# A change to a kernel

A Trainium2 kernel in Tile for eight cores. Each change is traced through the code before it is run; then its result is given, and at the end why.

## The inputs

From the reference program:

~~~python
kernel_name = 'mk_adj_preln_d1_adj_r2_b6136f'
_drawn_inputs = setup_float32
def setup_float32(seed: int=0):
    np.random.seed(seed)
    _w = jnp.asarray
    def _rec_inputs():
        import jax
        import jax.numpy as jnp
        _gk = jax.random.key(0)
        x = 0.0002141 + 1 * jax.random.normal(jax.random.fold_in(_gk, 1), (8192, 64), jnp.float32)
        _w = (1.0 + jnp.arange(8192, dtype=jnp.float32)) ** (-0.5)
        _w = _w / _w.mean()
        _pij = jnp.clip(0.000976562 * _w[:, None] * _w[None, :], 0.0, 1.0)
        _a = jax.random.uniform(jax.random.fold_in(_gk, 2), (8192, 8192)) < _pij
        _a = jnp.logical_or(_a, jnp.eye(8192, dtype=bool))
        _af = _a.astype(jnp.float32)
        _af = _af * jax.random.uniform(jax.random.fold_in(_gk, 3), (8192, 8192), jnp.float32, 0.05, 1)
        adj = _af
        return (x, adj)
    x, adj = _rec_inputs()
    def _L0_gnn_setup():
        import jax, jax.numpy as jnp
        import numpy as np
        N, D = (6144, 64)
        def _ggc(x, adj, W, wih, whh, bih, bhh):
            m = adj @ (x @ W)
            gi = m @ wih.T + bih
            gh = x @ whh.T + bhh
            i_r, i_z, i_n = jnp.split(gi, 3, axis=-1)
            h_r, h_z, h_n = jnp.split(gh, 3, axis=-1)
            r = jax.nn.sigmoid(i_r + h_r)
            z = jax.nn.sigmoid(i_z + h_z)
            n = jnp.tanh(i_n + r * h_n)
            return (1.0 - z) * n + z * x
        key = jax.random.key(0)
        ks = jax.random.split(key, 8)
        s = 1.0 / np.sqrt(D)
        return {'x': jax.random.normal(ks[0], (N, D), jnp.float32), 'adj': jax.random.uniform(ks[1], (N, N), jnp.float32), 'W1': jax.random.normal(ks[2], (D, D), jnp.float32) * s, 'wih1': jax.random.normal(ks[3], (3 * D, D), jnp.float32) * s, 'whh1': jax.random.normal(ks[4], (3 * D, D), jnp.float32) * s, 'bih1': jnp.zeros((3 * D,), jnp.float32), 'bhh1': jnp.zeros((3 * D,), jnp.float32), 'W2': jax.random.normal(ks[5], (D, D), jnp.float32) * s, 'wih2': jax.random.normal(ks[6], (3 * D, D), jnp.float32) * s, 'whh2': jax.random.normal(ks[7], (3 * D, D), jnp.float32) * s, 'bih2': jnp.zeros((3 * D,), jnp.float32), 'bhh2': jnp.zeros((3 * D,), jnp.float32)}
    _L0_gnn_all = _L0_gnn_setup()
    _L0_gnn_in = {k: v for k, v in _L0_gnn_all.items() if k in ('W1', 'wih1', 'whh1', 'bih1', 'bhh1', 'W2', 'wih2', 'whh2', 'bih2', 'bhh2')}
    del _L0_gnn_all
    return {'x': x, 'adj': adj, 'L0_gnn_W1': _L0_gnn_in['W1'], 'L0_gnn_wih1': _L0_gnn_in['wih1'], 'L0_gnn_whh1': _L0_gnn_in['whh1'], 'L0_gnn_bih1': _L0_gnn_in['bih1'], 'L0_gnn_bhh1': _L0_gnn_in['bhh1'], 'L0_gnn_W2': _L0_gnn_in['W2'], 'L0_gnn_wih2': _L0_gnn_in['wih2'], 'L0_gnn_whh2': _L0_gnn_in['whh2'], 'L0_gnn_bih2': _L0_gnn_in['bih2'], 'L0_gnn_bhh2': _L0_gnn_in['bhh2']}
def setup_float32(seed=0):
    import zlib
    import numpy as np
    out = dict(_drawn_inputs(seed))
    spreads = {'L0_gnn_bih1': (0.0, 0.328),
     'L0_gnn_bhh1': (0.0, 0.573),
     'L0_gnn_bih2': (0.0, 0.33),
     'L0_gnn_bhh2': (0.0, 0.543)}
    factors = {}
    for name, (base, spread) in spreads.items():
        noise = np.random.default_rng([zlib.crc32(name.encode()), seed]).standard_normal(out[name].shape)
        drawn = base * np.exp(spread * noise) if base else spread * noise
        out[name] = jnp.asarray(drawn.astype(out[name].dtype))
    for name, factor in factors.items():
        out[name] = (out[name] * factor).astype(out[name].dtype)
    return out
def setup_inputs():
    return {k: jnp.asarray(v).astype(jnp.bfloat16) for k, v in setup_float32(0).items()}
~~~

## The kernel

This version passes the check below.

~~~python
import numpy as np
import concourse.bass as bass
from concourse import mybir
from concourse.masks import make_identity
BF = mybir.dt.bfloat16
F32 = mybir.dt.float32
AF = mybir.ActivationFunctionType
ALU = mybir.AluOpType
AX = mybir.AxisListType
ET = mybir.EngineType
CORES = ("core_a", "core_b", "hbm")
def input_shard_spec():
    return {"x": (CORES, None), "adj": (CORES, None)}
PIECES = [(t, 0, 4) for t in range(6)] + [(t, g, 2) for t in (6, 7) for g in (0, 2)]
UNITS = {i: [(0, 2), (2, 4), (4, 6), (6, 8)] for i in range(10)}
for i in (0, 1):
    UNITS[i][1:2] = [(2, 3), (3, 4)]
for i in range(4):
    UNITS[i][-2:] = [(4, 5), (5, 6), (6, 7), (7, 8)]
for i in (4, 5):
    UNITS[i][-1:] = [(6, 7), (7, 8)]
def kernel(tc, ins, outs):
    nc = tc.nc
    pe, dve, act, pool, sp = nc.tensor, nc.vector, nc.scalar, nc.gpsimd, nc.sync
    x, adj, out = ins["x"], ins["adj"], outs[0]
    with (
        tc.sbuf_pool(name="big", bufs=1) as big,
        tc.sbuf_pool(name="stage", bufs=9) as stage,
        tc.sbuf_pool(name="work", bufs=2) as work,
        tc.psum_pool(name="acc", bufs=1) as accp,
        tc.psum_pool(name="ps1", bufs=2) as ps1,
        tc.psum_pool(name="ps4", bufs=2) as ps4,
        tc.psum_pool(name="psr", bufs=1) as psr,
    ):
        T = big.tile([128, 8, 32, 128], F32, name="T")
        Tb = T[:].rearrange("p t b c -> p (t b c)").bitcast(BF).rearrange("p (t b c two) -> p t b c two", t=8, b=32, two=2)
        V1g = [big.tile([128, 8, 4, 64], BF, name=f"V1g{t}") for t in range(2)]
        V2g = [big.tile([128, 2 * n, 64], BF, name=f"V2g{i}") for i, (_, _, n) in enumerate(PIECES)]
        yg = big.tile([128, 2, 8, 256], BF, name="yg")
        xt = big.tile([128, 4, 2, 64], BF, name="xt")
        xr = big.tile([128, 2, 256], BF, name="xr")
        h0c = big.tile([128, 512], BF, name="h0c")
        h0s = big.tile([128, 512], BF, name="h0s")
        h1c = big.tile([128, 512], BF, name="h1c")
        h1s = big.tile([128, 512], BF, name="h1s")
        idb = big.tile([128, 128], BF, name="idb")
        Wp = [big.tile([128, 2, 64], BF, name=f"Wp{l}") for l in range(2)]
        wraw = big.tile([64, 4, 3, 64], BF, name="wraw")
        wih = [big.tile([128, 3, 64], BF, name=f"wih{l}") for l in range(2)]
        whh = [big.tile([128, 3, 128], BF, name=f"whh{l}") for l in range(2)]
        braw = big.tile([12, 64], BF, name="braw")
        bT = big.tile([128, 12], F32, name="bT")
        bsum = big.tile([128, 2, 3], F32, name="bsum")
        L2 = [accp.tile([128, 512], F32, name=f"L2{h}") for h in range(2)]
        xd = [x[half * 512:half * 512 + 512, :].rearrange("(i p) d -> p i d", p=128) for half in range(2)]
        act.dma_start(out=xt[:, :, 0, :], in_=xd[0])
        act.dma_start(out=xt[:, :, 1, :], in_=xd[1])
        tiny = big.tile([128, 4], F32, name="tiny")
        pool.memset(tiny[:], 1.0)
        act.activation(tiny[:, 0:1], tiny[:, 1:2], AF.Sqrt)
        st = {}
        def load(t, g):
            s = stage.tile([128, 2048], BF, name="st")
            st[t, g] = s
            for q in range(4):
                sp.dma_start(out=s[32 * q:32 * q + 32, :],
                             in_=adj[128 * t + 32 * g:128 * t + 32 * g + 32, 2048 * q:2048 * q + 2048])
        def tr(t, g, lo=0, hi=32):
            while len(st) < min(32, 4 * t + g + 9):
                load(*divmod(len(st), 4))
            dve.transpose(T[:, t, lo:hi, 32 * g:32 * g + 32],
                          st[t, g][:].bitcast(F32).rearrange("p (h b r) -> p b h r", h=2, b=32)[:, lo:hi])
        def lw(m):
            pool.dma_start(out=wraw[:, m], in_=ins["L0_gnn_" + ["wih1", "whh1", "wih2", "whh2"][m]][:, :].rearrange("(g p) d -> p g d", g=3))
        def lb(m):
            pool.dma_start(out=braw[3 * m:3 * m + 3, :], in_=ins["L0_gnn_" + ["bih1", "bhh1", "bih2", "bhh2"][m]][:].rearrange("(g d) -> g d", g=3))
        def lW(l, half):
            (act if l == 0 else pool).dma_start(out=Wp[l][64 * half:64 * half + 64, half, :], in_=ins[f"L0_gnn_W{l + 1}"][:, :])
        lW(0, 0)
        lW(0, 1)
        while len(st) < 9:
            load(*divmod(len(st), 4))
        make_identity(nc, idb[:])
        for l in range(2):
            pool.memset(Wp[l][0:64, 1, :], 0.0)
            pool.memset(Wp[l][64:128, 0, :], 0.0)
            pool.memset(whh[l][:], 0.0)
        pool.memset(h1c[:], 0.0)
        pool.memset(h1s[:], 0.0)
        for m in range(2):
            lw(m)
        for m in range(4):
            lb(m)
        groups = [list(range(8))]
        with tc.collective(replica_groups=groups, shared_outs=[v[:] for v in V1g + V2g] + [yg[:]], sems=16) as cc, \
                tc.manual_schedule(engines={ET.PE, ET.DVE, ET.Activation, ET.Pool, ET.SP}):
            xg = xt[:].rearrange("p i h d -> p (i h) d")
            s1 = work.tile([128, 8], F32, name="s1")
            scr = T[:, 7].rearrange("p b c -> p (b c)")
            xc = scr[:, 0:512].rearrange("p (g d) -> p g d", d=64)
            sq = scr[:, 512:1024].rearrange("p (g d) -> p g d", d=64)
            sB = scr[:, 1024:1536].bitcast(BF)
            hb = sB[:, 0:512].rearrange("p (i f) -> p i f", i=4)
            dve.tensor_reduce(s1[:], xg, AX.X, ALU.add)
            dve.tensor_scalar(s1[:], s1[:], -1.0 / 64, None, ALU.mult)
            dve.tensor_tensor(xc, xg, s1[:].unsqueeze(2).to_broadcast([128, 8, 64]), ALU.add)
            dve.tensor_tensor(sq, xc, xc, ALU.mult)
            s2 = work.tile([128, 8], F32, name="s2")
            dve.tensor_reduce(s2[:], sq, AX.X, ALU.add)
            dve.tensor_scalar(s2[:], s2[:], 1.0 / 64, 1e-5, ALU.mult, ALU.add)
            act.activation(s2[:], s2[:], AF.Sqrt)
            act.activation(tiny[:, 2:3], tiny[:, 0:1], AF.Sigmoid)
            dve.reciprocal(s2[:], s2[:])
            dve.scalar_tensor_tensor(hb.rearrange("p i (h d) -> p (i h) d", h=2), xc, 0.0,
                                     s2[:].unsqueeze(2).to_broadcast([128, 8, 64]), ALU.max, ALU.mult)
            hT = ps1.tile([128, 512], BF, name="hT", tag="a")
            for i in range(4):
                pe.transpose(hT[:, 128 * i:128 * i + 128], hb[:, i, :], idb[:])
            act.copy(h0c[:].rearrange("d (ib par pr) -> d ib par pr", par=2, pr=16),
                     hT[:].rearrange("d (ib pr par) -> d ib par pr", par=2, pr=16))
            dve.tensor_copy(h0s[:], hT[:])
            v1p = ps1.tile([128, 8, 64], F32, name="v1p", tag="a")
            v1s = sB[:, 512:1024].rearrange("p (t f) -> p t f", t=8)
            for t in range(8):
                pe.matmul(v1p[:, t, :], lhsT=h0c[:, 128 * (t % 4):128 * (t % 4) + 128], rhs=Wp[0][:, t // 4, :], start=True, stop=True)
            for hh in range(2):
                act.copy(v1s[:, 4 * hh:4 * hh + 4, :], v1p[:, 4 * hh:4 * hh + 4, :])
            for k in range(2):
                inc = cc.remote_dma_broadcast_einops(V1g[k][:].rearrange("p b t f -> p (b t f)"), v1s[:, 4 * k:4 * k + 4, :].rearrange("p t f -> p (t f)"),
                                                     remote_sem=cc.sems[k], repeat="R (bp pr) f -> S (R pr) (bp f)", sizes=dict(pr=16))
                cc.wait_inc(cc.sems[k], inc, acquire=[V1g[k][:]])
            def prep(m):
                wp = psr.tile([128, 3, 64], BF, name="wp", tag="rz" if m % 2 else "vp")
                for g in range(3):
                    for half in range(2):
                        pe.transpose(wp[64 * half:64 * half + 64, g, :], wraw[:, m, g, :], idb[0:64, 0:64], tile_position=(0, 64 * half))
                if m % 2 == 0:
                    act.copy(wih[m // 2][:], wp[:])
                else:
                    for half in range(2):
                        hs = slice(64 * half, 64 * half + 64)
                        act.copy(whh[m // 2][hs, :, hs], wp[hs, :, :])
            prep(0)
            prep(1)
            bp = ps4.tile([128, 12], BF, name="bp", tag="hn")
            for half in range(2):
                pe.transpose(bp[64 * half:64 * half + 64, :], braw[:], idb[0:12, 0:12], tile_position=(0, 64 * half))
            act.copy(bT[:], bp[:])
            lW(1, 0)
            lW(1, 1)
            lw(2)
            lw(3)
            xrows = x[:, :].rearrange("(h k p j) d -> k h p (j d)", h=2, k=2, j=4)
            for k in range(2):
                for h in range(2):
                    for s in range(2):
                        pool.dma_start(out=xr[64 * s + 32 * h:64 * s + 32 * h + 32, k], in_=xrows[k, h, 32 * s:32 * s + 32])
            def biases():
                for l in range(2):
                    dve.tensor_tensor(bsum[:, l, 0:2], bT[:, 6 * l:6 * l + 2], bT[:, 6 * l + 3:6 * l + 5], ALU.add)
                dve.tensor_scalar(bsum[:, 0, 2:3], bsum[:, 0, 1:2], -1.0, None, ALU.mult)
            def bias(l, what, P):
                return {"r": bsum[P, l, 0:1], "z": bsum[P, l, 1:2], "nz": bsum[P, l, 2:3],
                        "in": bT[P, 6 * l + 2:6 * l + 3], "hn": bT[P, 6 * l + 5:6 * l + 6]}[what]
            S = {}
            def l1(i, lo, hi):
                t, b0, n = PIECES[i]
                if lo == 0:
                    S.setdefault(i, {})["acc"] = (ps1.tile([128, 32 * n], F32, name="l1acc", tag="a"))
                acc = S[i]["acc"]
                c = slice(32 * b0, 32 * b0 + 32 * n)
                for b in range(lo, hi):
                    for par in range(2):
                        pe.matmul(acc[64 * par:64 * par + 64, :], lhsT=V1g[b // 16][:, 2 * (b % 4) + par, (b // 4) % 4, :],
                                  rhs=Tb[:, t, b, c, par], start=b == 0, stop=b == 31, tile_position=(0, 64 * par))
            def ev(i):
                n = 32 * PIECES[i][2]
                S[i]["ms"] = ms = work.tile([128, n], BF, name="ms")
                act.copy(ms[:], S[i]["acc"][:])
            def geo(i):
                t, b0, n = PIECES[i]
                half = t // 4
                P = slice(64 * half, 64 * half + 64)
                c0 = 128 * (t % 4) + 32 * b0
                return half, P, c0, 32 * n
            spare = [None]
            def warm():
                pe.matmul(spare[0][:, 320:512], lhsT=idb[:], rhs=h0s[:, 0:192], start=True, stop=True, skip_group_check=True)
            def gh(i):
                half, P, c0, n = geo(i)
                RZ = psr.tile([128, 2, 128], F32, name="RZ", tag="rz")
                HN = ps4.tile([128, 512], F32, name="HN", tag="hn")
                spare[0] = HN
                kw = dict(tile_position=(0, 64 * half), skip_group_check=True)
                hh = h0s[:, c0:c0 + n]
                pe.matmul(RZ[P, 0, 0:n], lhsT=whh[0][:, 0, P], rhs=hh, start=True, stop=False, **kw)
                pe.matmul(RZ[P, 1, 0:n], lhsT=whh[0][:, 1, P], rhs=hh, start=False, stop=False, **kw)
                pe.matmul(HN[P, 0:n], lhsT=whh[0][:, 2, P], rhs=hh, start=True, stop=True, **kw)
                S.setdefault(i, {}).update(HN=HN, RZ=RZ)
            def gi(i):
                half, P, c0, n = geo(i)
                kw = dict(tile_position=(0, 64 * half), skip_group_check=True)
                RZ, HN, ms = S[i]["RZ"], S[i]["HN"], S[i]["ms"]
                pe.matmul(RZ[P, 0, 0:n], lhsT=wih[0][:, 0, :], rhs=ms[:], start=False, stop=True, **kw)
                pe.matmul(RZ[P, 1, 0:n], lhsT=wih[0][:, 1, :], rhs=ms[:], start=False, stop=True, **kw)
                pe.matmul(HN[P, 128:128 + n], lhsT=wih[0][:, 2, :], rhs=ms[:], start=False, stop=True, **kw)
            def sig(i):
                half, P, c0, n = geo(i)
                RZ = S[i]["RZ"]
                r = work.tile([128, 128], BF, name="r")
                z = work.tile([128, 128], BF, name="z")
                zc = work.tile([128, 128], BF, name="zc")
                act.activation(r[P, 0:n], RZ[P, 0, 0:n], AF.Sigmoid, bias=bias(0, "r", P))
                act.activation(z[P, 0:n], RZ[P, 1, 0:n], AF.Sigmoid, bias=bias(0, "z", P))
                if i >= 5:
                    act.activation(zc[P, 0:n], RZ[P, 1, 0:n], AF.Sigmoid, bias=bias(0, "nz", P), scale=-1.0)
                else:
                    pool.tensor_scalar(zc[P, 0:n], z[P, 0:n], -1.0, 1.0, ALU.mult, ALU.add)
                zh = work.tile([128, 128], F32, name="zh")
                pool.tensor_tensor(zh[P, 0:n], z[P, 0:n], h0s[P, c0:c0 + n], ALU.mult)
                S[i].update(r=r, zc=zc, zh=zh)
            def d1(i):
                half, P, c0, n = geo(i)
                s = S[i]
                HN = s["HN"]
                u = work.tile([128, 128], F32, name="u")
                dve.scalar_tensor_tensor(u[P, 0:n], HN[P, 0:n], bias(0, "hn", P), s["r"][P, 0:n], ALU.add, ALU.mult)
                dve.tensor_tensor(u[P, 0:n], u[P, 0:n], HN[P, 128:128 + n], ALU.add)
                s["u"] = u
            def th(i):
                half, P, c0, n = geo(i)
                s = S[i]
                u = s["u"]
                nn = work.tile([128, 128], BF, name="nn")
                act.activation(nn[P, 0:n], u[P, 0:n], AF.Tanh, bias=bias(0, "in", P))
                s["nn"] = nn
            def d2(i):
                half, P, c0, n = geo(i)
                s = S[i]
                nn = s["nn"]
                a = work.tile([128, 128], F32, name="a")
                s["a"] = a
                eng = dve
                eng.tensor_tensor(a[P, 0:n], nn[P, 0:n], s["zc"][P, 0:n], ALU.mult)
                eng.tensor_tensor(a[P, 0:n], a[P, 0:n], s["zh"][P, 0:n], ALU.add)
            def rl(i):
                half, P, c0, n = geo(i)
                a = S[i]["a"]
                act.activation(h1c[P, c0:c0 + n].rearrange("d (ib par pr) -> d ib par pr", par=2, pr=16),
                               a[P, 0:n].rearrange("d (ib pr par) -> d ib par pr", par=2, pr=16), AF.Relu)
                pool.tensor_scalar(h1s[P, c0:c0 + n], a[P, 0:n], 0.0, None, ALU.max)
            def v2(i):
                half, P, c0, n = geo(i)
                vp = psr.tile([128, 64], F32, name="vp", tag="vp")
                pe.matmul(vp[0:n, :], lhsT=h1c[:, c0:c0 + n], rhs=Wp[1][:, half, :], start=True, stop=True, skip_group_check=True)
                S[i]["vp"] = vp
            def snd(i):
                half, P, c0, n = geo(i)
                vp = S[i]["vp"]
                vs = work.tile([128, 64], BF, name="vs")
                act.copy(vs[0:n, :], vp[0:n, :])
                inc = cc.remote_dma_broadcast_einops(V2g[i][:].rearrange("p b f -> p (b f)"), vs[0:n, :], remote_sem=cc.sems[2 + i],
                                                     repeat="R (bp pr) f -> S (R pr) (bp f)", sizes=dict(pr=16))
                cc.wait_inc(cc.sems[2 + i], inc, acquire=[V2g[i][:]])
            started = set()
            def unit(t0, t1, i, bb):
                tp, b0, n = PIECES[i]
                k = t0 % 4 // 2
                c = 256 * (t0 // 4) + 128 * (t0 % 2)
                for par in range(2):
                    pe.matmul(L2[k][64 * par:64 * par + 64, c:c + 128 * (t1 - t0)],
                              lhsT=V2g[i][:, 2 * bb + par, :], rhs=Tb[:, t0:t1, 4 * tp + b0 + bb, :, par],
                              start=(k, par) not in started, stop=False, tile_position=(0, 64 * par), skip_group_check=True)
                    started.add((k, par))
            A = slice(0, 128)
            G2 = []
            R2 = [None, None]
            def gh2(k):
                c = slice(256 * k, 256 * k + 256)
                grz = psr.tile([128, 2, 256], F32, name="grz", tag="vp" if k else "rz")
                ghi = ps4.tile([128, 2, 256], F32, name="ghi", tag="hn")
                G2.append((grz, ghi))
                for gi, (gt, slot, stt) in enumerate(((grz, 0, True), (grz, 1, False), (ghi, 0, True))):
                    pe.matmul(gt[:, slot, :], lhsT=whh[1][:, gi, :], rhs=h1s[:, c], start=stt, stop=False, skip_group_check=True)
            def w2(k, a, b):
                return R2[k][0][:, a:b]
            def m2(k):
                R2[k] = (stage.tile([128, 2048], BF, name="st"), stage.tile([128, 2048], BF, name="st"))
                act.copy(R2[k][1][:, 0:512], L2[k][:])
            def gi2(k, gi):
                gt, slot = ((G2[k][0], 0), (G2[k][0], 1), (G2[k][1], 1))[gi]
                for half in range(2):
                    pe.matmul(gt[64 * half:64 * half + 64, slot, :], lhsT=wih[1][:, gi, :], rhs=R2[k][1][:, 256 * half:256 * half + 256],
                              start=False, stop=True, tile_position=(0, 64 * half), skip_group_check=True)
            PARTS = [(0, 0, 128), (0, 128, 128), (1, 0, 128), (1, 128, 128)]
            def v_(q, slot):
                k, lo, w = PARTS[q]
                return R2[k][0][:, 256 * slot + lo:256 * slot + lo + w]
            def u_(q):
                k, lo, w = PARTS[q]
                return R2[k][1][:].bitcast(F32)[:, 512 + lo:512 + lo + w]
            def g_(q, t, slot):
                k, lo, w = PARTS[q]
                return G2[k][t][:, slot, lo:lo + w]
            def r2(q):
                act.activation(v_(q, 0), g_(q, 0, 0), AF.Sigmoid, bias=bias(1, "r", A))
            def z2(q):
                act.activation(v_(q, 1), g_(q, 0, 1), AF.Sigmoid, bias=bias(1, "z", A))
            def zz(q):
                k, lo, w = PARTS[q]
                pool.tensor_scalar(v_(q, 2), v_(q, 1), -1.0, 1.0, ALU.mult, ALU.add)
                pool.tensor_tensor(v_(q, 3), v_(q, 1), h1s[:, 256 * k + lo:256 * k + lo + w], ALU.mult)
            def u2(q):
                dve.scalar_tensor_tensor(u_(q), g_(q, 1, 0), bias(1, "hn", A), v_(q, 0), ALU.add, ALU.mult)
                dve.tensor_tensor(u_(q), u_(q), g_(q, 1, 1), ALU.add)
            def t2(q):
                act.activation(v_(q, 4), u_(q), AF.Tanh, bias=bias(1, "in", A))
            def a2(q):
                dve.tensor_tensor(v_(q, 5), v_(q, 4), v_(q, 2), ALU.mult)
            Y = [None] * 4
            def y2(q, si):
                k, lo, w = PARTS[q]
                if si == 0:
                    Y[q] = ps1.tile([128, 4, 64], F32, name="Y", tag="a")
                src = v_(q, 3) if si == 0 else v_(q, 5)
                n = w // 4
                for j in range(4):
                    for h in range(2):
                        H = slice(64 * h, 64 * h + 64)
                        p = lo // 2 + n * h
                        pe.matmul(Y[q][p:p + n, j, :], lhsT=src[H].rearrange("p (c j) -> p j c", j=4)[:, j, :], rhs=idb[H, H],
                                  start=(j == 0 and si == 0), stop=si == 1, tile_position=(64 * h, p), skip_group_check=True)
            def out2(q):
                k, lo, w = PARTS[q]
                P = slice(lo // 2, lo // 2 + w // 2)
                ys = R2[k][0][P, 1536:1792]
                dve.scalar_tensor_tensor(ys, Y[q][P].rearrange("p j d -> p (j d)"), 0.0, xr[P, k, :], ALU.max, ALU.add)
                inc = cc.remote_dma_broadcast_einops(yg[P, k], ys, remote_sem=cc.sems[12 + q], repeat="R p f -> S p R f")
                cc.wait_inc(cc.sems[12 + q], inc, acquire=[yg[P, k]])
            spare[0] = ps4.tile([128, 512], F32, name="spare", tag="hn")
            tasks = {}
            def task(key, eng, dur, prio, deps, fn, release=0.0):
                tasks[key] = (eng, dur, prio, deps, fn, release)
            early = [10.1] * 5 + [16.5, 18.2, 20.5]
            for k in range(32):
                t, g = divmod(k, 4)
                at = early[k] if k < 8 else 22.2 + 1.67 * (k - 8)
                m = 2 if t >= 4 else 1
                for hf in range(m):
                    task(("tr", t, g, hf), "DVE", 0.6 if m == 2 else 1.14, (1 if k < 28 else -1, k, hf), [], lambda t=t, g=g, hf=hf, w=32 // m: tr(t, g, w * hf, w * hf + w), at)
                if m == 1:
                    task(("tr", t, g, 1), "none", 0.0, (0, 0), [(("tr", t, g, 0), 0)], lambda: None)
            task(("bias",), "DVE", 0.2, (0, 0), [], biases, 11.5)
            task(("prep",), "PE", 0.6, (4, 0), [], lambda: (prep(2), prep(3)), 26.0)
            for i, (t, b0, n) in enumerate(PIECES):
                ld = 0.27 * n if i < 7 else 0.2 * n + 0.1
                cuts = [0, 8, 16, 24, 32]
                rate = 1.02
                for c, (lo, hi) in enumerate(zip(cuts, cuts[1:])):
                    task(("l1", i, c), "PE", max(0.28, 0.133 * n) * rate, (2, i), [(("tr", t, b0 + n - 1, c // 2), 0.15)] + ([(("l1", i, c - 1), 0)] if c else []),
                         lambda i=i, lo=lo, hi=hi: l1(i, lo, hi), 14.0)
                task(("ev", i), "ACT", 0.16, (0, i), [(("l1", i, 3), 0.2)], lambda i=i: ev(i))
                task(("gh", i), "PE", 0.16, (1, i), [(("l1", i, 1), 0)] + ([(("d1", i - 2), 0.2)] if i > 1 else []) + ([(("sig", i - 1), 0.2)] if i else []), lambda i=i: gh(i))
                task(("gi", i), "PE", 0.16, (0, i), [(("ev", i), 0.18), (("gh", i), 0)], lambda i=i: gi(i))
                task(("sig", i), "ACT", 0.5 if i < 5 else 0.75 if i < 6 else 0.6, (0, i), [(("gi", i), 0.2), (("bias",), 0)], lambda i=i: sig(i))
                task(("d1", i), "DVE", 0.6 if i < 6 else 0.46, (0 if i < 9 else -1, i), [(("sig", i), 0.2 if i < 4 else -0.1 if i < 5 else -0.3)] + ([(("d2", 5), 0)] if i == 6 else []), lambda i=i: d1(i))
                task(("th", i), "ACT", 0.29, (0, i), [(("d1", i), 0.13)], lambda i=i: th(i))
                task(("d2", i), "DVE", 0.5, (0, i), [(("th", i), 0.13)], lambda i=i: d2(i))
                task(("rl", i), "ACT", 0.2, (0, i), [(("d2", i), 0.13)], lambda i=i: rl(i))
                task(("v2", i), "PE", 0.05, (0, i), [(("rl", i), 0.18)] + ([(("snd", i - 1), 0.2)] if i else []), lambda i=i: v2(i))
                task(("snd", i), "ACT", 0.1, (0, i), [(("v2", i), 0.18)], lambda i=i: snd(i))
                for t0, t1 in UNITS[i]:
                    for bb in range(n):
                        task(("unit", t0, i, bb), "PE", 0.066 * (t1 - t0), (3, t0 % 4 >= 2, i, t0, bb), [(("snd", i), {6: 2.5, 7: 1.6}.get(i, 1.1) if i >= 6 else 3.0), (("tr", t1 - 1, 3, 1), 0.15)],
                             lambda t0=t0, t1=t1, i=i, bb=bb: unit(t0, t1, i, bb))
            for k in range(2):
                task(("gh2", k), "PE", 0.45, (2, 9), [(("snd", 8 + k), 0.4)], lambda k=k: gh2(k))
                last = [(("unit", t0, i, bb), 0.2) for i in range(10) for t0, t1 in UNITS[i] for bb in range(PIECES[i][2]) if t0 % 4 // 2 == k]
                task(("m2", k), "ACT", 0.45, (-1, k), last, lambda k=k: m2(k))
                for gt in (0, 2, 1):
                    task(("gi2", k, gt), "PE", 0.2, (-1, k, gt != 0, -gt), [(("m2", k), 0.2), (("gh2", k), 0)], lambda k=k, gt=gt: gi2(k, gt))
            for q, (k, lo, w) in enumerate(PARTS):
                f = w == 256
                task(("r2", q), "ACT", 0.36 if f else 0.25, (-1, q), [(("gi2", k, 1), 0.25)], lambda q=q: r2(q))
                task(("z2", q), "ACT", 0.36 if f else 0.25, (0, q), [(("r2", q), 0)], lambda q=q: z2(q))
                task(("zz", q), "Pool", 0.75 if f else 0.65, (0, q), [(("z2", q), 0.15)], lambda q=q: zz(q))
                task(("u2", q), "DVE", 0.86 if f else 0.6, (0, q), [(("r2", q), 0.15), (("gi2", k, 2), 0.2)], lambda q=q: u2(q))
                task(("t2", q), "ACT", 0.4 if f else 0.29, (-1, q), [(("u2", q), 0.13)], lambda q=q: t2(q))
                task(("y2", q, 0), "PE", 0.3, (0, q), [(("zz", q), 0.2)], lambda q=q: y2(q, 0))
                task(("a2", q), "DVE", 0.2, (-1, q), [(("t2", q), 0.2), (("zz", q), 0.1)], lambda q=q: a2(q))
                task(("y2", q, 1), "PE", 0.3, (-1, q), [(("a2", q), 0.2), (("y2", q, 0), 0)], lambda q=q: y2(q, 1))
                task(("out2", q), "DVE", 0.33, (-1, q), [(("y2", q, 1), 0.2)], lambda q=q: out2(q))
            free = dict(none=0.0, PE=0.0, DVE=0.0, ACT=0.0, Pool=0.0)
            end = {}
            left = dict(tasks)
            while left:
                best = {}
                for key, (eng, dur, prio, deps, fn, release) in left.items():
                    if all(d in end for d, _ in deps):
                        ready = max([release] + [end[d] + lag for d, lag in deps])
                        best.setdefault(eng, []).append((ready, prio, key))
                eng, begin = min(((e, max(free[e], min(c[0] for c in cs))) for e, cs in best.items()), key=lambda v: v[1])
                _, key = min((c[1], c[2]) for c in best[eng] if c[0] <= begin)
                if eng == "PE" and free[eng] < 66.0:
                    at = max(free[eng], 11.0)
                    while begin - at > 0.3:
                        warm()
                        at += 0.17
                free[eng] = end[key] = begin + tasks[key][1]
                del left[key]
                tasks[key][4]()
            o = out[:, :].rearrange("(r h k p j) d -> k h p r (j d)", r=8, h=2, k=2, j=4)
            for q in range(4):
                k, s = divmod(q, 2)
                for h in range(2):
                    sp.dma_start(out=o[k, h, 32 * s:32 * s + 32], in_=yg[64 * s + 32 * h:64 * s + 32 * h + 32, k])
~~~

## The check

Each version is built for the chip and then run in the instruction-level simulator with its race detector on. The run must end, and the outputs must be finite and agree with the reference within bounds. A version can fail by a data race, a semaphore race, a deadlock, NaN or inf, wrong values, a read of memory that it has not written, or a refusal by the build. The simulator fills memory that was never written with NaN and refuses most reads of bytes that still belong to an earlier tile. Tile gives a tile its slot at its first write; tiles of one tag take their slots in the order in which the code first writes them, while other ready work may be reordered; a deadlock over slots is found when the kernel is built. The race detector takes semaphore waits and drains, with what follows from them, as order. Queue order serves between TensorE's matmuls and transposes, except in the row-tile case below; on another engine it does not order a compute instruction's write after an earlier compute instruction's read, whatever the distance. It also counts as data races, when nothing orders them, two engines on one PSUM bank and 32-partition quadrant, reads included; two matmuls from different row tiles of one tiling mode into one bank and quadrant; and two Pool instructions in which different Q7 cores both read or both write the same 16 partitions, the cores being counted from each operand's start partition. A wait on an engine's compute instruction covers its earlier compute instructions. Most reads of SBUF or PSUM bytes last written under another tensor's name are refused, padding included.

## Change 1, to the kernel above

~~~diff
--- before.py
+++ after.py
@@ -1,6 +1,7 @@
 import numpy as np
 import concourse.bass as bass
 from concourse import mybir
+from concourse.libnrt import PhysicalAddress, get_dma_mask_from_physical, logical_to_physical_core_id
 from concourse.masks import make_identity
 BF = mybir.dt.bfloat16
 F32 = mybir.dt.float32
@@ -44,6 +45,7 @@
         h1c = big.tile([128, 512], BF, name="h1c")
         h1s = big.tile([128, 512], BF, name="h1s")
         idb = big.tile([128, 128], BF, name="idb")
+        idn = big.tile([128, 128], BF, name="idn")
         Wp = [big.tile([128, 2, 64], BF, name=f"Wp{l}") for l in range(2)]
         wraw = big.tile([64, 4, 3, 64], BF, name="wraw")
         wih = [big.tile([128, 3, 64], BF, name=f"wih{l}") for l in range(2)]
@@ -81,6 +83,7 @@
         while len(st) < 9:
             load(*divmod(len(st), 4))
         make_identity(nc, idb[:])
+        pool.tensor_scalar(idn[:], idb[:], -1.0, None, ALU.mult)
         for l in range(2):
             pool.memset(Wp[l][0:64, 1, :], 0.0)
             pool.memset(Wp[l][64:128, 0, :], 0.0)
@@ -308,35 +311,34 @@
                 act.activation(v_(q, 1), g_(q, 0, 1), AF.Sigmoid, bias=bias(1, "z", A))
             def zz(q):
                 k, lo, w = PARTS[q]
-                pool.tensor_scalar(v_(q, 2), v_(q, 1), -1.0, 1.0, ALU.mult, ALU.add)
-                pool.tensor_tensor(v_(q, 3), v_(q, 1), h1s[:, 256 * k + lo:256 * k + lo + w], ALU.mult)
+                dve.tensor_tensor(v_(q, 3), v_(q, 1), h1s[:, 256 * k + lo:256 * k + lo + w], ALU.mult)
             def u2(q):
                 dve.scalar_tensor_tensor(u_(q), g_(q, 1, 0), bias(1, "hn", A), v_(q, 0), ALU.add, ALU.mult)
                 dve.tensor_tensor(u_(q), u_(q), g_(q, 1, 1), ALU.add)
             def t2(q):
                 act.activation(v_(q, 4), u_(q), AF.Tanh, bias=bias(1, "in", A))
             def a2(q):
-                dve.tensor_tensor(v_(q, 5), v_(q, 4), v_(q, 2), ALU.mult)
+                dve.tensor_tensor(v_(q, 5), v_(q, 4), v_(q, 1), ALU.mult)
             Y = [None] * 4
+            ysr = []
             def y2(q, si):
                 k, lo, w = PARTS[q]
                 if si == 0:
                     Y[q] = ps1.tile([128, 4, 64], F32, name="Y", tag="a")
-                src = v_(q, 3) if si == 0 else v_(q, 5)
+                src = v_(q, 3 + si)
                 n = w // 4
                 for j in range(4):
                     for h in range(2):
                         H = slice(64 * h, 64 * h + 64)
                         p = lo // 2 + n * h
-                        pe.matmul(Y[q][p:p + n, j, :], lhsT=src[H].rearrange("p (c j) -> p j c", j=4)[:, j, :], rhs=idb[H, H],
-                                  start=(j == 0 and si == 0), stop=si == 1, tile_position=(64 * h, p), skip_group_check=True)
+                        pe.matmul(Y[q][p:p + n, j, :], lhsT=src[H].rearrange("p (c j) -> p j c", j=4)[:, j, :], rhs=(idn if si == 2 else idb)[H, H],
+                                  start=(j == 0 and si == 0), stop=si == 2, tile_position=(64 * h, p), skip_group_check=True)
             def out2(q):
                 k, lo, w = PARTS[q]
                 P = slice(lo // 2, lo // 2 + w // 2)
                 ys = R2[k][0][P, 1536:1792]
                 dve.scalar_tensor_tensor(ys, Y[q][P].rearrange("p j d -> p (j d)"), 0.0, xr[P, k, :], ALU.max, ALU.add)
-                inc = cc.remote_dma_broadcast_einops(yg[P, k], ys, remote_sem=cc.sems[12 + q], repeat="R p f -> S p R f")
-                cc.wait_inc(cc.sems[12 + q], inc, acquire=[yg[P, k]])
+                ysr.append((P, k, ys))
             spare[0] = ps4.tile([128, 512], F32, name="spare", tag="hn")
             tasks = {}
             def task(key, eng, dur, prio, deps, fn, release=0.0):
@@ -383,13 +385,14 @@
                 f = w == 256
                 task(("r2", q), "ACT", 0.36 if f else 0.25, (-1, q), [(("gi2", k, 1), 0.25)], lambda q=q: r2(q))
                 task(("z2", q), "ACT", 0.36 if f else 0.25, (0, q), [(("r2", q), 0)], lambda q=q: z2(q))
-                task(("zz", q), "Pool", 0.75 if f else 0.65, (0, q), [(("z2", q), 0.15)], lambda q=q: zz(q))
+                task(("zz", q), "DVE", 0.17, (0, q), [(("z2", q), 0.15)], lambda q=q: zz(q))
                 task(("u2", q), "DVE", 0.86 if f else 0.6, (0, q), [(("r2", q), 0.15), (("gi2", k, 2), 0.2)], lambda q=q: u2(q))
                 task(("t2", q), "ACT", 0.4 if f else 0.29, (-1, q), [(("u2", q), 0.13)], lambda q=q: t2(q))
                 task(("y2", q, 0), "PE", 0.3, (0, q), [(("zz", q), 0.2)], lambda q=q: y2(q, 0))
-                task(("a2", q), "DVE", 0.2, (-1, q), [(("t2", q), 0.2), (("zz", q), 0.1)], lambda q=q: a2(q))
-                task(("y2", q, 1), "PE", 0.3, (-1, q), [(("a2", q), 0.2), (("y2", q, 0), 0)], lambda q=q: y2(q, 1))
-                task(("out2", q), "DVE", 0.33, (-1, q), [(("y2", q, 1), 0.2)], lambda q=q: out2(q))
+                task(("a2", q), "DVE", 0.2, (-1, q), [(("t2", q), 0.2)], lambda q=q: a2(q))
+                task(("y2", q, 1), "PE", 0.3, (0, q), [(("t2", q), 0.2), (("y2", q, 0), 0)], lambda q=q: y2(q, 1))
+                task(("y2", q, 2), "PE", 0.3, (-1, q), [(("a2", q), 0.2), (("y2", q, 1), 0)], lambda q=q: y2(q, 2))
+                task(("out2", q), "DVE", 0.33, (-1, q), [(("y2", q, 2), 0.2)], lambda q=q: out2(q))
             free = dict(none=0.0, PE=0.0, DVE=0.0, ACT=0.0, Pool=0.0)
             end = {}
             left = dict(tasks)
@@ -409,6 +412,17 @@
                 free[eng] = end[key] = begin + tasks[key][1]
                 del left[key]
                 tasks[key][4]()
+            for arm in tc.SwitchCoreId([ET.Pool], n=128):
+                rank = arm.logical % 8
+                first = logical_to_physical_core_id(arm.logical - rank)
+                to = PhysicalAddress.from_phys(first)
+                mask = get_dma_mask_from_physical(int(arm), first)
+                for q, (P, k, ys) in enumerate(ysr):
+                    cc.remote_dma(yg[P, k, rank], ys, remote_sem=cc.sems[12 + q], pid=to.pnc, routing_id=to.rid, dma_engine_mask=mask)
+                if rank == 0:
+                    count = sum(get_dma_mask_from_physical(logical_to_physical_core_id(arm.logical + r), first).bit_count() for r in range(8))
+                    for q, (P, k, ys) in enumerate(ysr):
+                        cc.wait_inc(cc.sems[12 + q], count, acquire=[yg[P, k]])
             o = out[:, :].rearrange("(r h k p j) d -> k h p r (j d)", r=8, h=2, k=2, j=4)
             for q in range(4):
                 k, s = divmod(q, 2)
~~~

### Trace

1. The diff, hunk by hunk.
 - Import: three `libnrt` names for physical core addressing.
 - `idn`: a new `big` tile, [128,128] BF, 256 bytes per partition.
 - After `make_identity`: `pool.tensor_scalar(idn[:], idb[:], -1.0, None, ALU.mult)`.
 - `zz`: one DVE multiply into slot 3; the 1-z write into slot 2 is gone.
 - `a2`: its second operand is now slot 1 (z), not slot 2.
 - `y2`: three passes, slots 3, 4, 5, with `idn` in the last, into `Y` (ps1, tag "a").
 - `out2`: broadcast and wait removed; `ysr.append((P, k, ys))` instead.
 - Task table: `zz` moves to DVE, `y2` gains pass 2, `a2` loses its `zz` dependency.
 - After the scheduling loop: a Pool `SwitchCoreId`, with `remote_dma` to the group's first core on `cc.sems[12 + q]` and a wait in rank 0's arm only.

2. `idn`: is it written before use, and is it legal? `make_identity(nc, idb[:])` precedes it, and the whole 128 by 128 tile is written by Pool. Input and output are SBUF BF, so no PSUM operand reaches Pool. PE reads `idn[H, H]` with H = 0:64 or 64:128, all inside the tile. Growth is 256 bytes against T's 128 KiB and nine 4 KiB stage slots; it is small. The value is -1 on the diagonal and zero elsewhere. Closed.

3. Arithmetic. Before, the output before relu was z*h + n*(1-z). Now si=0 adds slot 3 = z*h, si=1 adds slot 4 = n, si=2 adds -(slot 5) with slot 5 = n*z. The sum is z*h + n - n*z, the same quantity. Rounding n*z to BF before the subtraction costs about one BF rounding of a number below 1, of the size the old slot 2 and slot 5 roundings already had. Closed.

4. Slots. `v_` uses `256 * slot + lo`. q=0: slots 3, 4, 5 start at 768, 1024, 1280; q=3: lo=128 and the last slot ends at 1280+128+128=1536. `ys` begins at 1536 and ends at 1792. No overlap. Slot 2 is no longer written, and nothing reads it.

5. PSUM flags in `y2`. For w=128, n=32. q=0: h=0 gives p=0, h=1 gives p=32; q=1 gives p=64 and 96. Do two row tiles meet in one bank and quadrant? Row tile 0 writes the quadrants at 0 and 64, row tile 64 those at 32 and 96, so no. `start` is true only at j=0, si=0, once per quadrant. By the Trainium skill's PSUM page that clears the whole bank in that quadrant; j=1, 2, 3 then find clear bits and overwrite. At si=1 and si=2 the columns of each j are set and accumulate. Since si=1 depends on `("y2", q, 0)` and si=2 on `("y2", q, 1)`, no accumulation precedes its start. Closed.

6. Can `a2` be issued before `z2` writes slot 1, now that `zz` is not a dependency? If `r2(0)` ends at e, `t2(0)` needs 0.15 + 0.6 + 0.13, so it is ready at e+0.88 at the earliest. ACT may first take `r2(1)` (to e+0.25) and perhaps `m2(1)` (to e+0.70), then `z2(0)`. `z2(1)` follows near e+1.24, while `t2(1)` waits for the second `u2`, near e+1.48. For q=2, `r2(2)` and `r2(3)` are among the contenders ahead of `z2(2)`. `z2` therefore comes first in issue, and Tile supplies the RAW wait. Closed.

7. `Y` slots: tag "a" has bufs=2, so `Y[2]` takes the slot of `Y[0]`, which needs `out2(0)`, hence `y2(0,2)` earlier on PE. With m2(0) ending at 0.45 and m2(1) at 0.9, `t2(0)` ends about 3.04, `a2(0)` about 3.47, and `y2(0,2)` starts about 3.67. `z2(2)` ends about 3.54 and `zz(2)` queues on DVE behind other work, so `y2(2,0)` comes after 4. For q=3, `zz(3)` queues behind `a2(1)`, so `y2(1,2)` stands before `y2(3,0)`. No cycle is found.

8. DVE neighbours. `zz` reads slot 1 and `h1s`, both SBUF from partition 0, so no two start quadrants differ. `a2` reads slots 4 and 1, also from partition 0. Closed.

9. Remote writes into rank 0. Arm `rank` sends `ys` of [64,256] into `yg[P, k, rank]`, also [64,256]. Eight ranks fill indices 0 to 7, and q=0..3 cover both halves P for k=0 and 1, so rank 0's `yg` is complete. Each q has its own semaphore, 12 to 15 of 16. The wait count is the sum over r=0..7 of the mask bits computed with the same function and target as the senders use. What the builder counts per mask bit is not printed; the arithmetic agrees on its face. `ys` lies in a stage tile that nothing reuses afterwards. No race appears here.

10. Ranks 1 to 7: who writes their `yg`? The removed line `remote_dma_broadcast_einops(yg[P, k], ys, ...)` delivered to every core. Now `first = logical_to_physical_core_id(arm.logical - rank)` names the same core for all eight: rank 0 from arm 0, rank 0 from arm 3, rank 0 from arm 7. No memset of `yg` exists; `shared_outs` only names it. So on seven cores no instruction and no remote write touches `yg`.

11. Do those cores read it? The tail is unconditional: after the loop over arms, `sp.dma_start(out=o[k, h, 32 * s:32 * s + 32], in_=yg[...])` runs eight times on every core. On rank 3, q=0, h=0 it copies `yg[0:32, 0]`, 8 x 256 BF values per partition, none written. There is no rank condition around it, and the removed per-core `cc.wait_inc` has no replacement there. On rank 0 the arm's acquire stands before the read and the data is whole.

12. Consequence. Unwritten memory holds NaN in the simulator, so the copies carry NaN into `out` on ranks 1 to 7. Only the inputs have a printed shard spec, so `out` appears as a full tensor on each core. Which core's `out` is compared is not printed. If only the first core's counts, and a copy of NaN bytes is tolerated, the rest holds together; the requirement that outputs be finite points the other way.

13. Weighing. Arithmetic, banks, slots and semaphores close. The one fault that holds on every schedule is the unwritten `yg` of seven cores, read by the unconditional output DMA. It should show as NaN in the outputs of those cores, or nearly as likely as a refused read of unwritten bytes. The remaining doubt is whether outputs other than rank 0's are looked at.

Verdict before the run: it produces NaN or inf (chance of passing: 42 in 100).

### Result

The version read memory that it had not written, or went out of bounds.

~~~text
concourse.bass_interp.WorkerFailure: Worker process crashed during simulation: 2 (exit code 1), 3 (exit code 1), 4 (exit code 1), 5 (exit code 1), 6 (exit code 1), 7 (exit code 1), 8 (exit code 1)
Worker 2 raised RuntimeError: Attempt to read data for sbuf tensor yg_128 (id: 19) accessed memory that's uninitialized
(The other workers' errors are in this exception's `raised`, and on stderr.)
~~~

## Trying a fix

Steps 10 and 11 found it: workers 2 to 8 are ranks 1 to 7, and `yg_128` is their unfilled `yg`. All eight cores write `out`, so a repair must deliver to each. Guarding the tail would leave seven outputs unwritten; replacing the `first`-only send fills them.

~~~diff
--- before.py
+++ after.py
@@ -413,15 +413,7 @@
                 del left[key]
                 tasks[key][4]()
-            for arm in tc.SwitchCoreId([ET.Pool], n=128):
-                rank = arm.logical % 8
-                first = logical_to_physical_core_id(arm.logical - rank)
-                to = PhysicalAddress.from_phys(first)
-                mask = get_dma_mask_from_physical(int(arm), first)
-                for q, (P, k, ys) in enumerate(ysr):
-                    cc.remote_dma(yg[P, k, rank], ys, remote_sem=cc.sems[12 + q], pid=to.pnc, routing_id=to.rid, dma_engine_mask=mask)
-                if rank == 0:
-                    count = sum(get_dma_mask_from_physical(logical_to_physical_core_id(arm.logical + r), first).bit_count() for r in range(8))
-                    for q, (P, k, ys) in enumerate(ysr):
-                        cc.wait_inc(cc.sems[12 + q], count, acquire=[yg[P, k]])
+            for q, (P, k, ys) in enumerate(ysr):
+                inc = cc.remote_dma_broadcast_einops(yg[P, k], ys, remote_sem=cc.sems[12 + q], repeat="R p f -> S p R f")
+                cc.wait_inc(cc.sems[12 + q], inc, acquire=[yg[P, k]])
             o = out[:, :].rearrange("(r h k p j) d -> k h p r (j d)", r=8, h=2, k=2, j=4)
             for q in range(4):
~~~

Each of the four deferred broadcasts fills its `yg[P, k]` on all eight cores, and the declared count holds that core's later output reads. The new arithmetic through `idn`, the DVE `zz` and the collected `ysr` stay. No tile or semaphore is added, and `ys` is not reused. The remaining risk is a race or a value error in the three-pass `y2` that the crash hid; the closed steps make that small. Chance of passing: 88 in 100.

The patched version passed the check.

The run confirms that broadcasts to all eight cores cure the unwritten read, with `idn`, the DVE `zz` and three-pass `y2` kept; it was not run on a chip. The sends to the first core alone are given up. "a repair must deliver to each" is not shown: which outputs are compared is not printed. A `rank == 0` guard on the output DMAs is another place to mend, untested.

## Why change 1 failed

`cc.wait_inc` only declares a count, so it can make a core's later reads wait but writes no bytes. Before the change `repeat="R p f -> S p R f"` pushed each `ys` into every core's `yg`, and that protected the unconditional output loop. On a chip, the failing version would copy leftover SBUF bytes into `out` on the seven other cores. Whether that harms depends on who reads those outputs.

The trace in hindsight. The verdict was wrong in form, right in cause. Steps 10 and 11 decided it: "no instruction and no remote write touches `yg`" on seven cores, and the output DMA is unconditional. Step 11 is false where it says that the removed per-core `cc.wait_inc` "has no replacement there": the output DMAs stand after the join, which pads the other arms' counts, so the wait existed and only the data was missing. Step 12 is false at "so the copies carry NaN into `out`": the simulator refused the read itself. Step 13 ranked that refusal second, "or nearly as likely". Step 12 rested on a guess about how a DMA treats unwritten bytes. Its doubt about which outputs are compared stays open, since the patched version fills `yg` on every core. Step 9's open count per mask bit stays open too, since the patched version no longer uses the masks.

To carry over. When a broadcast is narrowed to one receiver, check that every remaining read of the destination on the other cores is either made conditional or finds bytes that were written there.
